# A change to a kernel

A Trainium2 kernel in raw Bass. Each change is traced through the code before it is run; then its result is given, and at the end why.

## The inputs

From the reference program:

~~~python
kernel_name = 'mk_flamingo_gated_d2_seqx_r8_0d72a5'
~~~

The reference program's inputs, by name, type and shape:

~~~text
x: float32 [4, 256, 256]
ctx_1024: float32 [4, 256, 128]
g_xattn: float32 [2]
g_ffn: float32 [2]
L0_xattn_in_proj_w: float32 [256, 128]
L0_xattn_conv_w: float32 [256, 4]
L0_xattn_conv_b: float32 [256]
L0_xattn_x_proj_w: float32 [40, 256]
L0_xattn_dt_proj_w: float32 [256, 8]
L0_xattn_dt_proj_b: float32 [256]
L0_xattn_A_log: float32 [256, 16]
L0_xattn_D: float32 [256]
L0_ffn_w1: float32 [1024, 256]
L0_ffn_w2: float32 [256, 1024]
L1_xattn_Wq: float32 [256, 2048]
L1_xattn_Wk: float32 [128, 2048]
L1_xattn_Wv: float32 [128, 2048]
L1_xattn_Wo: float32 [2048, 256]
L1_xattn_gq: float32 [128]
L1_xattn_gk: float32 [128]
L1_ffn_gate_weight: float32 [8, 256]
L1_ffn_w_gate: float32 [8, 176, 256]
L1_ffn_w_up: float32 [8, 176, 256]
L1_ffn_w_down: float32 [8, 256, 176]
L1_ffn_sw_gate: float32 [352, 256]
L1_ffn_sw_up: float32 [352, 256]
L1_ffn_sw_down: float32 [256, 352]
~~~

## The kernel

This version passes the check below. Parts that the changes do not touch are left out, as marked.

~~~python
from contextlib import ExitStack
import numpy as np
import concourse.bass as bass
from concourse import mybir
F32 = mybir.dt.float32
F32R = mybir.dt.float32r
BF16 = mybir.dt.bfloat16
U32 = mybir.dt.uint32
ALU = mybir.AluOpType
ACT = mybir.ActivationFunctionType
AX = mybir.AxisListType
P = 128
B, S, DM = 4, 256, 256
DC = 128
T = B * S
NT = T // P
DI, NS, TAPS, DR = 256, 16, 4, 8
PAD = 4
CH = P // NS
ST = DI // CH
# ... lines 21 to 37 left out
AT = {
    "piece": -0.12, "piece_T": 2.18, "piece_pow": 0.835,
    "scores": 6.1, "head_max": 6.1, "probs_T": 8.21, "values": 9.81, "project_out": 10.31,
    "f_stat": 2.29, "f_norm": 2.79, "f_quant": 3.26, "f_xqT": 4.35, "f_up": 5.35, "f_square": 6.13, "f_peak": 7.14, "f_scale": 7.8, "f_scale2": 8.55, "f_round": 9.19,
    "f_hT": 9.53, "f_down": 10.2, "second": 2.94, "a_stat": 14.22, "a_xn": 15.22, "a_lnT": 16.53,
# ... lines 43 to 45 left out
    "m_stat": 10.53, "m_xn": 11.7, "m_T": 11.91, "m_route": 12.73, "m_pick": 13.31, "m_weight": 13.75, "m_spread": 14.49, "m_cwT": 15.97,
# ... lines 47 to 50 left out
END = 16 * B + 10.2
def plan():
    def at(base, k, *names):
        return [(base + AT[name], name, k) for name in names]
    for k in range(16 * B):
        if k < 2:
            yield AT["keys0"] + k, "piece", k
        else:
            yield from at(k, k, "piece")
        yield from at(k, k, "piece_T", "piece_pow", "scores", "head_max", "probs_T", "values", "project_out")
    for b in range(B):
        t, x0 = (0, "0") if b == 0 else (16 * (b - 1), "")
        for name in ("f_stat", "f_norm", "f_quant", "f_xqT", "a_stat", "a_xn", "a_lnT"):
            yield t + AT[name + x0], name, b
        for a in range(2):
            for name in ("f_up", "f_square", "f_peak", "f_scale", "f_scale2", "f_round", "f_hT", "f_down"):
                yield t + AT[name + x0] + AT["second" + x0] * a, name, 2 * b + a
        t = 16 * b + 15
        if b < B - 1:
            yield from at(t, b, "m_stat", "m_xn", "m_T", "m_route", "m_pick", "m_weight", "m_spread", "m_cwT")
    for name in ("m_stat", "m_xn", "m_T", "m_route", "m_pick", "m_weight", "m_spread", "m_cwT"):
        yield END + AT[name + "3"], name, B - 1
    for g in range(4):
        yield AT["G0"] + g, "G", g
    for b in range(B):
        yield AT["f_stat0"] + (-.1, .1, .8, .9)[b], "x1", b
    for n in range(5):
        yield AT["w_low0"] + .8 * n, "w_low", n
    yield END - 2, "w_split", 0
    yield END - 1.8, "w_split", 1
    yield END + .6, "w_split", 2
    yield END - 1.5, "x_split", 0
    yield END + AT["x_split1"], "x_split", 1
    for m, (ft, c) in enumerate(ORDER):
        yield from at(END + m, m, "gate", "up", "cw", "down")
# ... lines 86 to 94 stand in the diff
}
def in_order(engine, mine):
    after = AFTER.get(engine, {})
    for _, name, k in sorted(((t + after.get(name, 0), name, k) for t, name, k in plan() if name in mine), key=lambda e: e[0]):
        mine[name](k)
def build(nc, d):
    with ExitStack() as ctx:
        def sb(name, shape, dt=F32):
            return ctx.enter_context(nc.sbuf_tensor(name, shape, dt))
        def sem(name):
            return ctx.enter_context(nc.semaphore(name))
        ps = ctx.enter_context(nc.psum_tensor("ps", [P, 8, 512], F32))
        x = sb("x", [P, NT, DM])
        ctxn = sb("ctxn", [P, NT, DC])
        ctxH = sb("ctxH", [P, B, PAD + S], F32R)
        ctxL = sb("ctxL", [P, B, PAD + S], F32R)
        inT = sb("inT", [P, DI])
        cstage = sb("cstage", [P, 2048])
        u = sb("u", [P, 2, T])
        xp = sb("xp", [P, 2, 2 * P + DR])
        bcz = sb("bcz", [P, 4096])
        rA = sb("rA", [P, 8192], F32R)
        rK = sb("rK", [P, 4096], F32R)
        sel = sb("sel", [P, 8, P], F32R)
        nwin = sb("nwin", [P, 2 * P - CH])
        work = sb("work", [P, 9216])
# ... lines 121 to 126 stand in the diff
        ones = sb("ones", [P, P])
        acol = sb("acol", [P, ST])
        nacol = sb("nacol", [P, ST])
        dtw = sb("dtw", [DR, DI])
        ec = sb("ec", [P, 2, 3])
        gates = sb("gates", [P, 4])
        tg = sb("tg", [P, 4])
        gqk = sb("gqk", [P, 2])
        gkq = sb("gkq", [P, 1])
        st6 = sb("st6", [P, NT, 6])
        mv = sb("mv", [P, NT, 2])
        ve = sb("ve", [P, NT])
        rstd = sb("rstd", [P, NT])
        nb8 = sb("nb8", [P, NT])
# ... lines 141 to 143 left out
        q8 = sb("q8", [P, 10, NT])
# ... lines 145 to 155 left out
        rti = sb("rti", [P, NT, E], U32)
# ... lines 157 to 161 left out
        sz = bcz[:, 2 * T:4 * T].rearrange("p (i l) -> p i l", i=NT)
        XD = rA[:, 0:4096].rearrange("p (s t) -> p s t", s=4)
        XU = rA[:, 4096:8192].rearrange("p (s t) -> p s t", s=4)
        ctxTr = work[:, 0:T]
        selr = work[:, T:2 * T].rearrange("p (j m) -> p j m", j=8)
        dab = [work[:, 2048:3072], cstage[:, 0:1024]]
        dex = [work[:, 3072:4096], cstage[:, 1024:2048]]
        dlt = [work[:, 4096:5120], stage[:, 4096:5120]]
        dre = [work[:, 5120:6144], stage[:, 5120:6144]]
        dtl = work[0:DR, 8192:9216]
        dA = [work[:, i * T:(i + 1) * T] for i in (0, 1)]
        dBu = [work[:, i * T:(i + 1) * T] for i in (2, 3)]
        hb = [work[:, i * T:(i + 1) * T] for i in (4, 5)]
        hC = [work[:, i * T:(i + 1) * T] for i in (6, 7, 8)]
# ... lines 176 to 182 left out
        xl = uf[:, 0:512].rearrange("p (i c) -> p i c", i=2)
        xq = uf[:, 512:768].bitcast(BF16).rearrange("p (i c) -> p i c", i=2)
        xqT = uf[:, 768:1024].bitcast(BF16).rearrange("p (k t) -> p k t", k=2)
        w1q = w12q[:, 0, :].rearrange("p (k f) -> p k f", k=2)
        w2q = w12q[:, 1, :].rearrange("p (k o) -> p k o", k=FT0)
        Wqr = stage[:, 0:4096]
        Wkr = cstage[:, 0:2048]
        WqH = rA[:, 0:4096].rearrange("p (k n) -> p k n", k=2)
        WqL = rA[:, 4096:8192].rearrange("p (k n) -> p k n", k=2)
        WkH, WkL = rK[:, 0:2048], rK[:, 2048:4096]
        WvT = stage[:, 4096:6144].rearrange("p (h c) -> p h c", c=DC)
        kT = stage[:, 0:3072].rearrange("p (g h t) -> p g h t", g=RING, h=GRP)
        qT = stage[:, 3072:6144].rearrange("p (g h t) -> p g h t", g=RING, h=GRP)
# ... lines 196 to 202 stand in the diff
        xmL = rA[:, 2048:4096].rearrange("p (k t) -> p k t", k=2)
        wr = [bcz[:, 768 * i:768 * i + 768] for i in range(4)]
        wH = [rA[:, 4096:4864], rA[:, 5632:6400], rA[:, 7168:7936]]
        wL = [rA[:, 4864:5632], rA[:, 6400:7168], sel[:, :, :].rearrange("p j m -> p (j m)")[:, 0:768]]
        hH = [rK[:, 1024 * i:1024 * i + 512] for i in range(3)]
        hL = [rK[:, 1024 * i + 512:1024 * i + 1024] for i in range(3)]
        sg = [work[:, 512 * i:512 * i + 512] for i in range(2)]
        hm = [work[:, 1024 + 512 * i:1536 + 512 * i] for i in range(2)]
        yo = [work[:, 2048 + 512 * i:2560 + 512 * i].rearrange("p (i c) -> p i c", i=2) for i in range(4)]
        xm = work[:, 7936:8448].rearrange("p (i c) -> p i c", i=2)
        cwHL = work[:, 8448:8576].rearrange("p (i m) -> p i m", i=2)
        rt = work[:, 8576:8960].rearrange("p (i a e) -> p i a e", i=NT, a=6)
        xmf = cstage[:, :].rearrange("p (k t) -> p k t", k=2)
        cwTf = uf[0:64, 1024:2048]
        esel = xT[0:64].rearrange("p a b k t -> p (a b k t)")[:, 0:FTR * P]
        cwT = rK[0:64, 3072:4096]
        s = {}
        for name in ("ld_ctxT ld_wc ld_x ld_sel ld_xp ld_small ld_w ld_ctxn ld_wq ld_wk ld_wo ld_wv ld_moe0 ld_moe1 ld_moe2 "
                     "ld_moe3 ld_esel ld_out dve_chain "
                     "pool_init ctx_split conv_w sel_ready conv_done u_done zstat zpow znb sz_done xproj_done "
                     "dtl_evac bc_evac dpre_done dabs drelu dexp done_1p dln ddelta dhi_done dlo_done "
# ... lines 224 to 232 stand in the diff
        block = ctx.enter_context(nc.Block())
        @block.sync
        def _(sp):
            sp.dma_start(inT[:, :], d["inT"]).then_inc(s["ld_wc"], 16)
            sp.dma_start(cstage[:, 0:1024], d["cw"].partition_broadcast(P)).then_inc(s["ld_wc"], 16)
            sp.dma_start(ctxTr, d["ctxT"]).then_inc(s["ld_ctxT"], 16)
            sp.dma_start(ec[:, :, :], d["ec"]).then_inc(s["ld_small"], 16)
            sp.dma_start(gates[:, :], d["gates"].partition_broadcast(P)).then_inc(s["ld_small"], 16)
            sp.dma_start(x[:, :, :], d["x"].rearrange("b (h p) c -> p (b h) c", p=P)).then_inc(s["ld_x"], 16)
            sp.dma_start(xp[:, :, :], d["xp"]).then_inc(s["ld_xp"], 16)
            sp.dma_start(dtw[:, :], d["dtw"]).then_inc(s["ld_small"], 16)
            sp.dma_start(acol[:, :], d["acol"]).then_inc(s["ld_small"], 16)
            sp.dma_start(gqk[:, :], d["gqk"]).then_inc(s["ld_small"], 16)
            sp.dma_start(selr, d["sel"]).then_inc(s["ld_sel"], 16)
# ... lines 247 to 250 left out
            sp.dma_start(ctxn[:, :, :], d["ctx"].rearrange("b (h p) c -> p (b h) c", p=P)).then_inc(s["ld_ctxn"], 16)
            sp.dma_start(gw[:, :, :], d["gw"]).then_inc(s["ld_ctxn"], 16)
            sp.dma_start(iota8[:, :], d["iota8"]).then_inc(s["ld_ctxn"], 16)
            sp.dma_start(G[:, :, :].rearrange("p h o -> p (h o)"), d["Wo"]).then_inc(s["ld_wo"], 16)
# ... lines 255 to 258 left out
            sp.wait_ge(s["yT_done"], 2 * B)
            sp.dma_start(stage[:, 4096:6144], d["WvT"]).then_inc(s["ld_wv"], 16)
            sp.wait_ge(s["x2_done"], NT)
# ... lines 262 to 265 left out
            for b in range(B):
                sp.wait_ge(s["out_done"], 2 * b + 2)
                sp.dma_start(d["out"][b].rearrange("(h p) c -> p h c", p=P), yo[b]).then_inc(s["ld_out"], 16)
            sp.wait_ge(s["ld_out"], 16 * B)
# ... lines 270 to 273 left out
        def three(pe, out, pairs):
            terms = [(a, r) for aH, aL, rH, rL in pairs for a, r in ((aH, rH), (aH, rL), (aL, rH))]
            for n, (a, r) in enumerate(terms):
                last = pe.matmul(out, a, r, start=(n == 0), stop=(n == len(terms) - 1))
            return last
        @block.tensor
        def _(pe):
# ... lines 281 to 283 left out
            for et in range(2):
                for hf in range(2):
                    w_ = slice(et * P, et * P + P)
                    for z, (aw, r) in enumerate(((wcH, ctxH), (wcH, ctxL), (wcL, ctxH))):
# ... lines 288 to 291 left out
                        for j in range(TAPS):
                            c0 = PAD - (TAPS - 1) + j
                            last = pe.matmul(ps[:, 2 * et + hf, :], aw[:, j, w_], r[:, 2 * hf:2 * hf + 2, c0:c0 + S],
# ... lines 295 to 320 left out
            def nsum(t):
# ... lines 322 to 325 left out
                for hf in range(2):
                    if t == ST - 1:
# ... lines 328 to 330 left out
                    if t == ST - 1 or hf == 1:
                        last.then_inc(s["nsum_done"], 1)
            pe.wait_ge(s["sel_ready"], 1)
            for t in range(ST):
# ... lines 335 to 339 left out
                for hf in range(2):
                    last = pe.matmul(ps[:, hf, :], sel[:, j, :], XD[:, g, 512 * hf:512 * hf + 512], start=True, stop=True)
# ... lines 342 to 346 left out
                for hf in range(2):
                    last = pe.matmul(ps[:, 2 + 2 * (t % 2) + hf, :], sel[:, j, :], XU[:, g, 512 * hf:512 * hf + 512],
                                     start=True, stop=True)
                last.then_inc(s["ubc_done"], 1)
                if t >= NSUM_LAG:
                    nsum(t - NSUM_LAG)
            for t in range(ST - NSUM_LAG, ST):
                nsum(t)
            pe.wait_ge(s["exp_done"], ST)
            pe.wait_ge(s["dbu_done"], ST)
            pe.wait_ge(s["yg_done"], 1)
            for et in range(2):
                for b in range(B):
                    if et == 1:
                        pe.wait_ge(s["yg_done"], b + 2)
                    for lh in range(2):
                        last = pe.transpose(ps[:, b, lh * DM + et * P:lh * DM + et * P + P],
                                            yg[:, et, b * S + lh * P:b * S + lh * P + P], ident[:, :])
# ... lines 365 to 369 left out
            def f_xqT(b):
                pe.wait_ge(s["fq"], b + 1)
                take(7, "fqT_evac", b + 1)
                for k in range(2):
                    for i in range(2):
                        last = pe.transpose(ps[:, 7, :].bitcast(BF16)[:, k * S + i * P:k * S + i * P + P],
                                            xq[:, i, k * P:k * P + P], identb[:, :])
                last.then_inc(s["fqT_done"], 1)
            def f_up(i):
# ... lines 379 to 392 left out
            def f_down(i):
                pe.wait_ge(s["fT_evac"], i + 1)
                take(6, "x2_done", i + 1)
# ... lines 396 to 398 left out
            def value_out(g):
                if g == 0:
                    pe.wait_ge(s["ld_wo"], 16)
                    pe.wait_ge(s["ld_wv"], 16)
                    pe.wait_ge(s["x1_done"], B)
                for n in (2 * g, 2 * g + 1):
                    if n >= 2:
                        pe.wait_ge(s["G_evac"], n - 1)
                    for a in range(2):
                        last = pe.matmul(ps[:, 4 + n % 2, a * DM:(a + 1) * DM], WvT[:, 2 * n + a, :], G[:, 2 * n + a, :],
                                         start=True, stop=True)
                    last.then_inc(s["G_done"], 1)
            def a_lnT(b):
                pe.wait_ge(s["axn"], 2 * b + 2)
                take(7, "axTL", b + 1)
                for k in range(2):
                    for i in range(2):
                        last = pe.transpose(ps[:, 7, k * S + i * P:k * S + i * P + P], xn[:, i, k * P:k * P + P], ident[:, :])
                last.then_inc(s["axT_done"], 1)
            def piece(p):
# ... lines 419 to 423 left out
                if kind < 2:
                    if p == 0:
                        pe.wait_ge(s["wk_split"], 2)
                    a_ = slice(PAD + tt * P, PAD + tt * P + P)
                    pairs = [(ctxH[:, b, a_], ctxL[:, b, a_], WkH[:, n_], WkL[:, n_])]
                else:
                    pe.wait_ge(s["axTH"], b + 1)
                    pe.wait_ge(s["axTL"], b + 1)
                    pe.wait_ge(s["wqh"], 4)
                    pe.wait_ge(s["wql"], 4)
                    a_ = slice(tt * P, tt * P + P)
                    pairs = [(xT[:, b % 2, 0, k, a_], xT[:, b % 2, 1, k, a_], WqH[:, k, n_], WqL[:, k, n_]) for k in range(2)]
                three(pe, ps[:, 6, :], pairs).then_inc(s["piece_done"], 1)
            def piece_T(p):
# ... lines 438 to 442 left out
                for a in range(GRP):
                    last = pe.transpose(ps[:, 7, a * P:a * P + P], praw[p % 4][:, a * P:a * P + P], ident[:, :])
                last.then_inc(s["pT_done"], 1)
            def scores(n):
                G_, a = divmod(n, GRP)
                if a == 0:
                    pe.wait_ge(s["pT_evac"], 4 * G_ + 4)
                if n >= 2:
                    pe.wait_ge(s["exps"], 2 * (n - 1))
                for qt in range(2):
                    last = pe.matmul(ps[:, n % 2, qt * S:qt * S + S], qT[:, G_ % RING, a, qt * P:qt * P + P],
                                     kT[:, G_ % RING, a, :], start=True, stop=True)
                last.then_inc(s["sc_done"], 1)
# ... lines 456 to 462 stand in the diff
                                            Pb[n % 4][:, qt, kt * P:kt * P + P], ident[:, :])
                last.then_inc(s["PT_done"], 1)
            def values(n):
# ... lines 466 to 478 stand in the diff
                if h == 0 and b >= 1:
                    pe.wait_ge(s["x3_done"], b)
                for qt in range(2):
                    last = pe.matmul(ps[:, 5, qt * DM:qt * DM + DM], Us[n % 3][:, qt * P:qt * P + P], G[:, h, :],
                                     start=(h == 0 and qt == 0), stop=(h == H - 1), skip_group_check=True)
                last.then_inc(s["y_done"], 1)
            def m_T(b):
                pe.wait_ge(s["mxn"], 2 * b + 2)
                take(7, "mxT_evac", b + 1)
                for k in range(2):
                    for i in range(2):
                        last = pe.transpose(ps[:, 7, k * S + i * P:k * S + i * P + P], xm[:, i, k * P:k * P + P], ident[:, :])
                last.then_inc(s["mxT_done"], 1)
            def m_route(b):
# ... lines 493 to 505 left out
            def product(m, which, bank):
# ... lines 507 to 509 left out
                return three(pe, ps[0:rows, bank, :],
# ... lines 511 to 513 left out
            def gate(m):
                ft, c = ORDER[m]
                if m == 0:
                    pe.wait_ge(s["U_evac"], 16 * B)
                    pe.wait_ge(s["x3_done"], B)
                    pe.wait_ge(s["raw_done"], 16 * B)
# ... lines 520 to 528 left out
                if m >= 1:
                    pe.wait_ge(s["m1_done"], m)
                product(m, 1, 5).then_inc(s["up_mm"], 1)
            def cw(m):
                ft, c = ORDER[m]
                t_ = slice(c * 512, c * 512 + 512)
                if ft < FTR:
                    pe.wait_ge(s["cwc"], c + 1)
                    if m >= 1:
                        pe.wait_ge(s["m2_done"], m)
                    pe.matmul(ps[:, 6, :], esel[:, ft * P:ft * P + P], cwT[:, t_], start=True, stop=True).then_inc(s["cw_mm"], 1)
            def down(m):
                ft, c = ORDER[m]
                rows = min(P, FALL - ft * P)
# ... lines 543 to 549 stand in the diff
                    terms = ((hH[m % 3], wH[ft % FIRST]), (hH[m % 3], wL[ft % FIRST]), (hL[m % 3], wH[ft % FIRST]))
                    for z, (a, w) in enumerate(terms):
                        last = pe.matmul(ps[:, i // 2, (i % 2) * DM:(i % 2) * DM + DM], a[0:rows, a_], w[0:rows, 512:768],
                                         start=(ft == 0 and z == 0 and i % 2 == 0), stop=(ft == FT - 1 and z == 2),
                                         skip_group_check=True)
                last.then_inc(s["down_done"], 1)
            mine = dict(piece=piece, scores=scores, piece_T=piece_T, probs_T=probs_T, project_out=project_out, values=values,
                        f_xqT=f_xqT, f_up=f_up, f_hT=f_hT, f_down=f_down, G=value_out, a_lnT=a_lnT, m_T=m_T, m_route=m_route,
                        m_cwT=m_cwT, gate=gate, up=up, cw=cw, down=down)
            in_order("pe", mine)
        @block.scalar
        def _(act):
            act.wait_ge(s["ld_ctxT"], 16)
            act.copy(ctxH[:, :, PAD:], ctxTr.rearrange("p (b l) -> p b l", b=B)).then_inc(s["ctx_split"], 1)
# ... lines 564 to 566 left out
            act.copy(identb[:, :], ident[:, :]).then_inc(s["gate_done"], 1)
# ... lines 568 to 578 left out
            act.copy(dtl, ps[0:DR, 0:2, :].rearrange("p a n -> p (a n)")).then_inc(s["dtl_evac"], 1)
# ... lines 580 to 598 left out
            def soft_hi(part):
# ... lines 600 to 603 left out
                act.copy(XD[r_, 2 * et + half, c_], dlt[et][r_, c_]).then_inc(s["dhi_done"], 1)
                act.wait_ge(s["ddelta"], 2 * c + 2)
                act.copy(XU[r_, 2 * et + half, c_], dab[et][r_, c_]).then_inc(s["dhi_done"], 1)
# ... lines 607 to 612 left out
            act.copy(Bs, ps[:, 6:8, :].rearrange("p a n -> p (a n)")).then_inc(s["bc_evac"], 1)
# ... lines 614 to 616 left out
            act.copy(Cs, ps[:, 6:8, :].rearrange("p a n -> p (a n)")).then_inc(s["bc_evac"], 1)
# ... lines 618 to 620 left out
            for t in range(ST):
# ... lines 622 to 624 left out
                act.activation(dA[t % 2].rearrange("p (b l) -> p b l", b=B)[:, :, 1:S],
                               ps[:, 0:2, :].rearrange("p a (b l) -> p (a b) l", b=2)[:, :, 1:S], ACT.Exp,
# ... lines 627 to 639 left out
            def f_up(i):
# ... lines 641 to 644 left out
                    act.wait_ge(s["mm1_done"], 2 * i + n + 1)
                    act.activation(g1[:, 512 * n:512 * n + 512], ps[:, 6 + n, :], ACT.Gelu, scale=q8[:, 6, i:i + 1]
                                   ).then_inc(s["g1_done"], 1)
                act.wait_ge(s["g1_done"], 2 * i + 2)
                if i >= 2:
                    act.wait_ge(s["fhq"], i - 1)
                act.activation(g2[i % 2], g1, ACT.Gelu).then_inc(s["fact"], 1)
            def f_square(i):
                act.wait_ge(s["fact"], 2 * i + 1)
                act.activation(g1, g2[i % 2], ACT.Square, accum_out=q8[:, 7, i:i + 1]).then_inc(s["fact"], 1)
            def value_out(g):
                for n in (2 * g, 2 * g + 1):
                    act.wait_ge(s["G_done"], n + 1)
# ... lines 658 to 665 stand in the diff
            def a_lnT(b):
                act.wait_ge(s["axT_done"], b + 1)
                if b >= 2:
                    act.wait_ge(s["piece_done"], 16 * (b - 1))
                act.copy(xT[:, b % 2, 0, :, :].rearrange("p k t -> p (k t)"), ps[:, 7, :]).then_inc(s["axTH"], 1)
            def piece(p):
                act.wait_ge(s["piece_done"], p + 1)
                if p >= 4:
                    act.wait_ge(s["pT_done"], p - 3)
                    act.wait_ge(s["psq_done"], p - 3)
                act.copy(praw[p % 4], ps[:, 6, :]).then_inc(s["raw_done"], 1)
            def softmax(n):
                act.wait_ge(s["hmax"], 2 * n + 2)
                if n >= 4:
                    act.wait_ge(s["PT_done"], n - 3)
                for qt in range(2):
                    act.activation(Pb[n % 4][:, qt, :], ps[:, n % 2, qt * S:qt * S + S], ACT.Exp,
                                   bias=hs[:, n % 4, 2 + qt:3 + qt], scale=rq[:, (n // GRP) % RING, n % GRP, qt:qt + 1],
                                   accum_out=hs[:, n % 4, 4 + qt:5 + qt]).then_inc(s["exps"], 1)
            def PT_half(n):
# ... lines 686 to 692 stand in the diff
                    act.activation(rt[:, i, 0, :], ps[:, 7, i * E:i * E + E], ACT.Exp, bias=rt[:, i, 4, 0:1],
                                   accum_out=rt[:, i, 4, 1:2]).then_inc(s["rexp"], 1)
            def x_split(c):
                act.wait_ge(s["mxT_evac"], 2 * c + 2)
                act.wait_ge(s["piece_done"], 16 * B)
                for k in range(2):
                    act.copy(xmH[:, k, c * 512:c * 512 + 512], xmf[:, k, c * 512:c * 512 + 512]).then_inc(s["xmh"], 1)
            def w_split(ft):
                act.wait_ge(s[f"ld_moe{ft % 4}"], 16 * (ft // 4 + 1))
                act.wait_ge(s["piece_done"], 16 * B)
                if ft >= FIRST:
                    act.wait_ge(s["down_done"], ORDER.index((ft - FIRST, 1)) + 1)
                act.copy(wH[ft % FIRST], wr[ft % 4]).then_inc(s["wsplit"], 1)
            def silu(m):
                rows = min(P, FALL - ORDER[m][0] * P)
                act.wait_ge(s["gate_mm"], m + 1)
                if m == 0:
                    act.wait_ge(s["pT_done"], 16 * B)
                    act.wait_ge(s["psq_done"], 16 * B)
# ... lines 712 to 714 left out
            def hidden_hi(m):
# ... lines 716 to 722 left out
                act.copy(hH[m % 3][0:rows, :], hm[m % 2][0:rows, :]).then_inc(s["hH_done"], 1)
            mine = dict(piece=piece, scores=softmax, probs_T=PT_half, f_stat=f_stat, f_up=f_up, f_square=f_square, G=value_out, a_lnT=a_lnT,
                        m_route=m_route, x_split=x_split, w_split=w_split, gate=silu, cw=hidden_hi)
            in_order("act", mine)
        @block.vector
        def _(dve):
# ... lines 729 to 738 left out
            dve.tensor_tensor(ctxL[:, :, PAD:], ctxTr.rearrange("p (b l) -> p b l", b=B), ctxH[:, :, PAD:].bitcast(F32), ALU.subtract
                              ).then_inc(s["ctx_split"], 1)
            dve.wait_ge(s["conv_w"], 2)
            dve.tensor_tensor(wcL, wc, wcH.bitcast(F32), ALU.subtract).then_inc(s["conv_w"], 1)
# ... lines 743 to 753 left out
            stats(range(NT), "zstat", 0)
# ... lines 755 to 757 left out
            dve.tensor_copy(sel[:, :, :], selr).then_inc(s["sel_ready"], 1)
# ... lines 759 to 775 left out
            def soft_1p(c):
                et, c_ = SOFT[c]
                dve.wait_ge(s["done_1p"], c + 1)
                link(dve.scalar_tensor_tensor(dex[et][:, c_], dab[et][:, c_], 1.0, dex[et][:, c_], ALU.subtract, ALU.subtract))
                dve.wait_ge(s["drelu"], c + 1)
                link(dve.tensor_tensor(dex[et][:, c_], dre[et][:, c_], dex[et][:, c_], ALU.subtract))
# ... lines 782 to 787 left out
            def soft_lo(part):
# ... lines 789 to 793 left out
                dve.tensor_tensor(XD[o_, 2 * et + half, c_], dlt[et][r_, c_], XD[r_, 2 * et + half, c_].bitcast(F32),
                                  ALU.subtract).then_inc(s["dlo_done"], 1)
                dve.wait_ge(s["ddelta"], 2 * c + 2)
                dve.wait_ge(s["dhi_done"], 2 * part + 2)
                dve.tensor_tensor(XU[o_, 2 * et + half, c_], dab[et][r_, c_], XU[r_, 2 * et + half, c_].bitcast(F32),
                                  ALU.subtract).then_inc(s["dlo_done"], 1)
# ... lines 800 to 808 left out
            def dbu(t):
                dve.wait_ge(s["ubc_done"], t + 1)
# ... lines 811 to 817 left out
            def y_last(b):
                c_ = slice(b * S, b * S + S)
                dve.wait_ge(s["nsum_done"], ST + b // 2)
                dve.scalar_tensor_tensor(yg[:, 1, c_], u[:, 1, c_], ec[:, 1, 2:3], ps[:, 6 + b // 2, (b % 2) * S:(b % 2) * S + S],
# ... lines 822 to 829 left out
            def y_gate(et):
                dve.wait_ge(s["yevac"], et + 1)
                dve.wait_ge(s["sz_done"], NT)
                ygv = yg[:, et, :].rearrange("p (b l) -> p b l", b=B)
                dve.tensor_tensor(ygv, ygv, sz.rearrange("p (b h) l -> p h b l", h=2)[:, et], ALU.mult).then_inc(s["yg_done"], 1)
            dbu(0)
            for t in range(ST):
                if t + 1 < ST:
# ... lines 838 to 854 left out
            def x1(b):
# ... lines 856 to 858 left out
                dve.wait_ge(s["yT_done"], B + b + 1)
                x_ = x[:, 2 * b:2 * b + 2, :].rearrange("p i c -> p (i c)")
                dve.scalar_tensor_tensor(x_, ps[:, b, :], tg[:, 0:1], x_, ALU.mult, ALU.add).then_inc(s["x1_done"], 1)
            def f_stat(b):
# ... lines 863 to 865 left out
            def f_norm(b):
# ... lines 867 to 870 left out
                for i in range(2):
                    dve.tensor_scalar(xl[:, i, :], x[:, 2 * b + i, :], mv[:, 2 * b + i, 0:1], rstd[:, 2 * b + i:2 * b + i + 1],
                                      ALU.subtract, ALU.mult).then_inc(s["fxl"], 1)
# ... lines 874 to 881 left out
            def f_quant(b):
                z = slice(2 * b, 2 * b + 2)
                if b == 0:
                    link(dve.tensor_scalar(k2[:, :], mw[:, 1:2], tg[:, 1:2], 1.0 / 127.0, ALU.mult, ALU.mult))
                dve.wait_ge(s["fxl"], 2 * b + 2)
                link(dve.tensor_reduce(q8[:, 2, z], xl, AX.X, ALU.max, apply_absolute_value=True))
                dve.wait_ge(s["fpow"], 2 * b + 2)
                row_scales(q8[:, 1, z], q8[:, 2, z], z, DM)
                row_steps(q8[:, 1, z], z, DM)
                dve.tensor_scalar(q8[:, 6, z], q8[:, 3, z], mw[:, 0:1], 1.0 / 127.0, ALU.mult, ALU.mult).then_inc(s["fscale"], 1)
                for i in range(2):
                    link(dve.tensor_scalar(xl[:, i, :], xl[:, i, :], q8[:, 5, 2 * b + i:2 * b + i + 1], MAGIC, ALU.mult, ALU.add))
                dve.tensor_scalar(xq.rearrange("p i c -> p (i c)"), xl.rearrange("p i c -> p (i c)"), MAGIC, None, ALU.subtract
                                  ).then_inc(s["fq"], 1)
            def w_low(n):
                if n == 0:
# ... lines 898 to 903 stand in the diff
                    dve.wait_ge(s["wqh"], n)
                    dve.tensor_tensor(WqL[:, k, 1024 * c:1024 * c + 1024], Wqr[:, 1024 * (n - 1):1024 * n],
                                      WqH[:, k, 1024 * c:1024 * c + 1024].bitcast(F32), ALU.subtract).then_inc(s["wql"], 1)
            def f_xqT(b):
                dve.wait_ge(s["fqT_done"], b + 1)
                dve.tensor_copy(xqT.rearrange("p k t -> p (k t)"), ps[:, 7, :].bitcast(BF16)[:, 0:512]).then_inc(s["fqT_evac"], 1)
            def f_peak(i):
                dve.wait_ge(s["fact"], 2 * i + 1)
                link(dve.tensor_reduce(q8[:, 2, i:i + 1], g2[i % 2], AX.X, ALU.max, apply_absolute_value=True))
            def f_scale(i):
                i_ = slice(i, i + 1)
                dve.wait_ge(s["fpow2"], i + 1)
                row_scales(q8[:, 8, i_], q8[:, 2, i_], i_, INNER)
# ... lines 917 to 920 left out
            def f_round(i):
# ... lines 922 to 924 left out
                dve.tensor_scalar(hq, g2[i % 2], MAGIC, None, ALU.subtract).then_inc(s["fhq"], 1)
# ... lines 926 to 928 left out
            def f_down(i):
                dve.wait_ge(s["mm2_done"], i + 1)
                dve.scalar_tensor_tensor(x[:, i, :], ps[:, 6, 0:DM], q8[:, 9, i:i + 1], x[:, i, :], ALU.mult, ALU.add
                                         ).then_inc(s["x2_done"], 1)
            def a_ln(b):
                dve.wait_ge(s["x2_done"], 2 * b + 2)
                stats(range(2 * b, 2 * b + 2), "aln", 5 * b)
            def a_xn(b):
                dve.wait_ge(s["apow"], b + 1)
                for i in range(2):
                    dve.tensor_scalar(xn[:, i, :], x[:, 2 * b + i, :], mv[:, 2 * b + i, 0:1], rstd[:, 2 * b + i:2 * b + i + 1],
                                      ALU.subtract, ALU.mult).then_inc(s["axn"], 1)
            def a_lnT(b):
                dve.wait_ge(s["axTH"], b + 1)
                dve.tensor_tensor(xT[:, b % 2, 1, :, :].rearrange("p k t -> p (k t)"), ps[:, 7, :],
                                  xT[:, b % 2, 0, :, :].rearrange("p k t -> p (k t)").bitcast(F32), ALU.subtract
                                  ).then_inc(s["axTL"], 1)
            def piece_stats(p):
                dve.wait_ge(s["psq_done"], p + 1)
                if p >= 4:
                    dve.wait_ge(s["prv_done"], p - 3)
                dve.tensor_reduce(rr[:, p % 4, :], psq[p % 2].rearrange("p (a c) -> p a c", a=GRP), AX.X, ALU.add
                                  ).then_inc(s["prs"], 1)
                dve.wait_ge(s["prs"], 2 * p + 1)
                dve.tensor_scalar(rr[:, p % 4, :], rr[:, p % 4, :], 1.0 / P, EPS, ALU.mult, ALU.add).then_inc(s["prs"], 1)
            def piece_evac(p):
# ... lines 955 to 958 left out
                if G_ >= RING:
                    dve.wait_ge(s["sc_done"], GRP * (G_ - RING + 1))
                if p == 0:
                    dve.wait_ge(s["wql"], 4)
                    dve.wait_ge(s["G_done"], H // 2)
                if kind < 2:
                    dve.tensor_scalar(dst, src, gkq[:, 0:1], None, ALU.mult).then_inc(s["pT_evac"], 1)
                else:
                    dve.tensor_copy(dst, src).then_inc(s["pT_evac"], 1)
            def head_max(n):
                dve.wait_ge(s["sc_done"], n + 1)
                if n >= 4:
                    dve.wait_ge(s["pnorm_done"], n - 3)
                dve.tensor_reduce(hs[:, n % 4, 0:2], ps[:, n % 2, :].rearrange("p (a k) -> p a k", a=2), AX.X, ALU.max
                                  ).then_inc(s["hmax"], 1)
                dve.wait_ge(s["hmax"], 2 * n + 1)
                if n % GRP == 0:
                    dve.wait_ge(s["prv_done"], 4 * (n // GRP) + 4)
                dve.scalar_tensor_tensor(hs[:, n % 4, 2:4], hs[:, n % 4, 0:2], -1.0, rq[:, (n // GRP) % RING, n % GRP, :],
                                         ALU.mult, ALU.mult).then_inc(s["hmax"], 1)
# ... lines 979 to 984 stand in the diff
                    dve.wait_ge(s["y_done"], n - 2)
                dve.tensor_copy(Us[n % 3], ps[:, 4, 0:S]).then_inc(s["U_evac"], 1)
            def x3(b):
                dve.wait_ge(s["y_done"], H * (b + 1))
                x_ = x[:, 2 * b:2 * b + 2, :].rearrange("p i c -> p (i c)")
                dve.scalar_tensor_tensor(x_, ps[:, 5, :], tg[:, 2:3], x_, ALU.mult, ALU.add).then_inc(s["x3_done"], 1)
            def y_ready(n):
                if n % H == H - 1:
                    x3(n // H)
            def m_ln(b):
                dve.wait_ge(s["x3_done"], b + 1)
                stats(range(2 * b, 2 * b + 2), "mln", 5 * b)
            def m_xn(b):
                dve.wait_ge(s["mpow"], b + 1)
                for i in range(2):
                    dve.tensor_scalar(xm[:, i, :], x[:, 2 * b + i, :], mv[:, 2 * b + i, 0:1], rstd[:, 2 * b + i:2 * b + i + 1],
                                      ALU.subtract, ALU.mult).then_inc(s["mxn"], 1)
            def m_T(b):
                dve.wait_ge(s["mxT_done"], b + 1)
                dve.tensor_copy(xmf[:, :, b * S:b * S + S], ps[:, 7, :].rearrange("p (k t) -> p k t", k=2)).then_inc(s["mxT_evac"], 1)
            def m_route(b):
# ... lines 1006 to 1025 left out
            def m_spread(b):
# ... lines 1027 to 1036 left out
                dve.tensor_tensor(cwHL[:, :, 32:32 + E], rt[:, z, 5, :], cwR[:, :, :].bitcast(F32), ALU.subtract
                                  ).then_inc(s["cw_ready"], 1)
            def m_cwT(b):
                dve.wait_ge(s["cwT_done"], b + 1)
                dve.tensor_copy(cwTf[:, b * S:b * S + S], ps[0:64, 7, 0:S]).then_inc(s["cwT_evac"], 1)
                if b == 1:
                    dve.wait_ge(s["cwT_evac"], 2)
                if b == B - 1:
                    dve.wait_ge(s["cwT_evac"], B)
                    dve.tensor_copy(cwT[:, 512:1024], cwTf[:, 512:1024]).then_inc(s["cwc"], 1)
            def x_split(c):
                for k in range(2):
                    dve.wait_ge(s["xmh"], 2 * c + k + 1)
                    dve.tensor_tensor(xmL[:, k, c * 512:c * 512 + 512], xmf[:, k, c * 512:c * 512 + 512],
                                      xmH[:, k, c * 512:c * 512 + 512].bitcast(F32), ALU.subtract).then_inc(s["xml"], 1)
                if c == 0:
                    dve.wait_ge(s["piece_done"], 16 * B)
                    dve.tensor_copy(cwT[:, 0:512], cwTf[:, 0:512]).then_inc(s["cwc"], 1)
            def w_split(ft):
                dve.wait_ge(s["wsplit"], ft + 1)
                dve.tensor_tensor(wL[ft % FIRST], wr[ft % 4], wH[ft % FIRST].bitcast(F32), ALU.subtract).then_inc(s["wsplitL"], 1)
            def gated(m):
                rows = min(P, FALL - ORDER[m][0] * P)
                dve.wait_ge(s["silu_done"], m + 1)
                dve.wait_ge(s["up_mm"], m + 1)
                if m >= 2:
                    dve.wait_ge(s["hL_done"], m - 1)
                    dve.wait_ge(s["hH_done"], m - 1)
                ins = dve.tensor_tensor(hm[m % 2][0:rows, :], ps[0:rows, 5, :], sg[m % 2][0:rows, :], ALU.mult)
                ins.then_inc(s["m1_done"], 1)
            def weighted(m):
                rows = min(P, FALL - ORDER[m][0] * P)
                hm_ = hm[m % 2][0:rows, :]
                if m < 2 * FTR:
# ... lines 1071 to 1077 stand in the diff
                        w_split=w_split, up=gated, cw=weighted)
            in_order("dve", mine)
            for b in range(B):
                dve.wait_ge(s["down_done"], 2 * FT - 1 + b // 2)
                for i in range(2):
                    dve.scalar_tensor_tensor(yo[b][:, i, :], ps[:, b, i * DM:i * DM + DM], tg[:, 3:4], x[:, 2 * b + i, :],
                                             ALU.mult, ALU.add).then_inc(s["out_done"], 1)
        @block.gpsimd
        def _(pool):
            pool.memset(ctxH[:, :, 0:PAD].bitcast(F32), 0.0).then_inc(s["pool_init"], 1)
            pool.memset(ctxL[:, :, 0:PAD].bitcast(F32), 0.0).then_inc(s["pool_init"], 1)
            pool.memset(phalf[:, :], 0.5).then_inc(s["pool_init"], 1)
            pool.memset(nhalf[:, :], -0.5).then_inc(s["pool_init"], 1)
            pool.memset(nmagic[:, :], -MAGIC).then_inc(s["pool_init"], 1)
            pool.memset(ones[:, :], 1.0).then_inc(s["pool_init"], 1)
            pool.wait_ge(s["pool_init"], 6)
            pool.wait_ge(s["zstat"], 2 * NT + 1)
            pool.tensor_tensor(rstd[:, :], ve[:, :], nhalf[:, 0:NT], ALU.pow).then_inc(s["zpow"], 1)
            pool.wait_ge(s["sel_ready"], 1)
            pool.wait_ge(s["ctx_split"], 2)
            for i in range(2):
                pool.memset(dA[i].rearrange("p (b l) -> p b l", b=B)[:, :, 0:1], 0.0).then_inc(s["pool_init"], 1)
# ... lines 1100 to 1103 left out
            for t in range(ST):
# ... lines 1105 to 1107 left out
                if t < ST - 1:
# ... lines 1109 to 1113 left out
            pool.wait_ge(s["sz_done"], NT)
            def f_stat(b):
# ... lines 1116 to 1133 left out
            def square(p):
                pool.wait_ge(s["raw_done"], p + 1)
                if p >= 2:
                    pool.wait_ge(s["prs"], 2 * (p - 2) + 1)
                pool.tensor_tensor(psq[p % 2], praw[p % 4], praw[p % 4], ALU.mult).then_inc(s["psq_done"], 1)
            def piece_pow(p):
                G_, kind = divmod(p, 4)
                pool.wait_ge(s["prs"], 2 * p + 2)
                if kind >= 2:
                    if G_ >= RING:
                        pool.wait_ge(s["exps"], 2 * GRP * (G_ - RING + 1))
# ... lines 1145 to 1147 left out
                pool.tensor_tensor(dst, rr[:, p % 4, :], nhalf[:, 0:GRP], ALU.pow).then_inc(s["prv_done"], 1)
                if kind < 2:
                    pool.wait_ge(s["prv_done"], p + 1)
# ... lines 1151 to 1153 left out
            def normalise(n):
                pool.wait_ge(s["hrec"], n + 1)
                pool.tensor_tensor(Pb[n % 4], Pb[n % 4], hs[:, n % 4, 6:8].unsqueeze(2).to_broadcast([P, 2, S]), ALU.mult
                                   ).then_inc(s["pnorm_done"], 1)
            def w_split(ft):
                if ft == 0:
                    pool.wait_ge(s["piece_done"], 16 * B)
                    pool.dma_start(esel, d["esel"]).then_inc(s["ld_esel"], 16)
            def expert(m):
                rows = min(P, FALL - ORDER[m][0] * P)
                pool.wait_ge(s["hH_done"], m + 1)
                pool.tensor_tensor(hL[m % 3][0:rows, :], hm[m % 2][0:rows, :], hH[m % 3][0:rows, :].bitcast(F32), ALU.subtract
                                   ).then_inc(s["hL_done"], 1)
            mine = dict(piece=square, piece_pow=piece_pow, scores=normalise, f_stat=f_stat, f_norm=f_norm2, f_peak=f_chain,
                        a_stat=a_ln, m_stat=m_ln, w_split=w_split, cw=expert)
            in_order("pool", mine)
def kernel(**inputs):
    import concourse.bacc as bacc
# ... lines 1172 to 1177 left out
    sel = np.stack([(p % 64 == 8 * j + m // NS) for j in range(8)], 1).astype(np.float32)
# ... lines 1179 to 1197 left out
    alog = a["L0_xattn_A_log"].reshape(ST, P).T
    arrays = {
        "x": a["x"], "ctx": a["ctx_1024"],
        "ctxT": c(a["ctx_1024"].reshape(T, DC).T),
        "inT": c(a["L0_xattn_in_proj_w"].T),
        "cw": c(a["L0_xattn_conv_w"].T.reshape(-1)),
        "ec": c(np.stack([a["L0_xattn_conv_b"], a["L0_xattn_dt_proj_b"], a["L0_xattn_D"]], 1).reshape(2, P, 3).transpose(1, 0, 2)),
        "gates": c(np.array([a["g_xattn"][0], a["g_ffn"][0], a["g_xattn"][1], a["g_ffn"][1]])),
        "xp": c(xpT), "dtw": c(a["L0_xattn_dt_proj_w"].T), "acol": c(alog),
        "gqk": c(np.stack([a["L1_xattn_gq"], a["L1_xattn_gk"]], 1)),
        "sel": sel, "nwin": nwin, "ident": np.eye(P, dtype=np.float32),
        "w1": c(rows(a["L0_ffn_w1"].T, 2).reshape(P, -1)), "w2": c(rows(a["L0_ffn_w2"].T, FT0).reshape(P, -1)),
        "Wq": c(rows(a["L1_xattn_Wq"], 2).reshape(P, -1)), "Wk": a["L1_xattn_Wk"],
        "WvT": c(a["L1_xattn_Wv"].reshape(DC, H, P).transpose(2, 1, 0).reshape(P, -1)),
        "Wo": c(rows(a["L1_xattn_Wo"], H).reshape(P, -1)),
# ... lines 1213 to 1219 stand in the diff
    r_ = run_bass_kernel_spmd(nc, [{"in_" + n: v for n, v in arrays.items()}], core_ids=[0])
    return r_.results[0]["out"]
~~~

## The check

Each version is built for the chip and then run in the instruction-level simulator with its race detector on. The run must end, and the outputs must be finite and agree with the reference within bounds. A version can fail by a data race, a semaphore race, a deadlock, NaN or inf, wrong values, a read of memory that it has not written, or a refusal by the build. The simulator fills memory that was never written with NaN and refuses most reads of bytes that still belong to an earlier tile.

## Change 1, to the kernel above

~~~diff
--- before.py
+++ after.py
@@ -86,9 +86,9 @@
         if c == 1 and ft + FIRST < FT:
             yield from at(END + m, ft + FIRST, "w_split")
 AFTER = {
-    "act": {"piece": 0.13, "scores": 0.4, "probs_T": 0.5, "f_up": 0.22, "f_stat": -0.28, "G": 0.69, "a_lnT": 0.35, "m_route": -0.17,
+    "act": {"piece": 0.13, "scores": 0.4, "probs_T": 0.5, "f_up": 0.22, "f_stat": -0.28, "G": 0.69, "a_lnT": 0.35, "m_route": 0.1,
             "x_split": 0.06, "w_split": 0.25, "gate": 0.55, "cw": 0.4},
-    "dve": {"piece": 0.65, "head_max": 0.2, "scores": 0.715, "piece_T": 0.13, "values": 0.39, "project_out": 0.08, "f_xqT": 0.1,
+    "dve": {"piece": 0.65, "head_max": 0.2, "scores": 0.715, "probs_T": 0.7, "piece_T": 0.13, "values": 0.39, "project_out": 0.08, "f_xqT": 0.1,
             "f_hT": 0.16, "f_down": 0.32, "a_lnT": 0, "m_T": 0.23, "m_route": 0.38, "m_cwT": -0.15, "x_split": 0.6, "w_split": 0.03,
             "up": 0.315, "cw": 0.16},
     "pool": {"f_norm": 0.02, "piece": 0.19, "scores": 1.24, "cw": 0.5, "f_peak": 0.12, "f_stat": -0.05, "a_stat": 0.14, "m_stat": 0.58},
@@ -121,6 +121,8 @@
         stage = sb("stage", [P, 6144])
         w12q = sb("w12q", [P, 2, 2048], BF16)
         G = sb("G", [P, H, DM])
+        PTr = sb("PTr", [P, 5, 512], F32R)
+        ctxnL = sb("ctxnL", [P, NT, DC], F32R)
         xT = sb("xT", [P, 2, 2, 2, S], F32R)
         ident = sb("ident", [P, P])
         identb = sb("identb", [P, P], BF16)
@@ -196,7 +198,9 @@
         praw = [work[:, 512 * i:512 * i + 512] for i in range(4)]
         psq = [work[:, 2048 + 512 * i:2560 + 512 * i] for i in range(2)]
         Pb = [work[:, 3072 + 512 * i:3584 + 512 * i].rearrange("p (q k) -> p q k", q=2) for i in range(4)]
-        PT = [work[:, 5120 + 512 * i:5632 + 512 * i].rearrange("p (k q) -> p k q", k=2) for i in range(3)]
+        PTH = [PTr[:, i, :].rearrange("p (k q) -> p k q", k=2) for i in range(3)]
+        PTL = [PTr[:, 3 + i, :].rearrange("p (k q) -> p k q", k=2) for i in range(2)]
+        ctxnH = sel
         Us = [work[:, 6656 + 256 * i:6912 + 256 * i] for i in range(3)]
         xn = work[:, 7424:7936].rearrange("p (i c) -> p i c", i=2)
         xmH = rA[:, 0:2048].rearrange("p (k t) -> p k t", k=2)
@@ -224,9 +228,9 @@
                      "wabs wsum_done iw_done round0 round1 wq_done nacol_done gate_done "
                      "dbc_done ubc_done exp_done dbu_done scan_done hc_done nsum_done yevac yg_done yT_done x1_done "
                      "fst fpow fnorm fxl fscale fq fqT_done fqT_evac mm1_done g1_done fact fpow2 fhq fT_done fT_evac mm2_done "
-                     "x2_done prs prv_done G_done G_evac wk_split wqh wql "
+                     "x2_done cn_split prs prv_done G_done G_evac wk_split wqh wql "
                      "aln apow axn axT_done axTH axTL piece_done raw_done psq_done pnorm pT_done pT_evac "
-                     "sc_done hmax exps hrec pnorm_done PT_done PT_evac U_done U_evac y_done x3_done "
+                     "sc_done hmax exps hrec pnorm_done PT_done PT_high PT_low U_done U_evac y_done x3_done "
                      "mln mpow mxn mxT_done mxT_evac cwz rl_done rneg rexp cw_ready cwT_done cwT_evac cwc xmh xml wsplit wsplitL "
                      "gate_mm up_mm cw_mm silu_done m1_done m2_done hH_done hL_done down_done out_done").split():
             s[name] = sem(name)
@@ -456,7 +460,7 @@
             def probs_T(n):
                 pe.wait_ge(s["pnorm_done"], n + 1)
                 if n >= 2:
-                    pe.wait_ge(s["PT_evac"], n - 1)
+                    pe.wait_ge(s["PT_low"], n - 1)
                 for kt in range(2):
                     for qt in range(2):
                         last = pe.transpose(ps[:, 2 + n % 2, kt * S + qt * P:kt * S + qt * P + P],
@@ -466,13 +470,13 @@
                 b = n // H
                 if n == 0:
                     pe.wait_ge(s["G_evac"], H // 2)
-                    pe.wait_ge(s["ld_ctxn"], 48)
-                pe.wait_ge(s["PT_evac"], n + 1)
+                    pe.wait_ge(s["cn_split"], 2)
+                pe.wait_ge(s["PT_high"], n + 1)
+                pe.wait_ge(s["PT_low"], n + 1)
                 if n >= 1:
                     pe.wait_ge(s["U_evac"], n)
-                for kt in range(2):
-                    last = pe.matmul(ps[:, 4, 0:S], ctxn[:, 2 * b + kt, :], PT[n % 3][:, kt, :], start=(kt == 0), stop=(kt == 1))
-                last.then_inc(s["U_done"], 1)
+                three(pe, ps[:, 4, 0:S], [(ctxnH[:, 2 * b + kt, :], ctxnL[:, 2 * b + kt, :], PTH[n % 3][:, kt, :], PTL[n % 2][:, kt, :])
+                                          for kt in range(2)]).then_inc(s["U_done"], 1)
             def project_out(n):
                 b, h = divmod(n, H)
                 pe.wait_ge(s["U_evac"], n + 1)
@@ -543,7 +547,7 @@
                 pe.wait_ge(s["hL_done"], m + 1)
                 if m == 0:
                     pe.wait_ge(s["exps"], 2 * 16 * B)
-                    pe.wait_ge(s["PT_evac"], 16 * B)
+                    pe.wait_ge(s["PT_low"], 16 * B)
                 for tt in range(4):
                     i = 4 * c + tt
                     a_ = slice(tt * P, tt * P + P)
@@ -658,8 +662,10 @@
                     act.copy(G[:, 2 * n:2 * n + 2, :].rearrange("p a n -> p (a n)"), ps[:, 4 + n % 2, :]).then_inc(s["G_evac"], 1)
             def f_stat(b):
                 if b == 0:
+                    act.wait_ge(s["ld_ctxn"], 48)
+                    act.wait_ge(s["ubc_done"], ST)
+                    act.copy(ctxnH[:, :, :], ctxn[:, :, :]).then_inc(s["cn_split"], 1)
                     act.wait_ge(s["ld_wq"], 16)
-                    act.wait_ge(s["ubc_done"], ST)
                     for n in range(4):
                         k, c = divmod(n, 2)
                         act.copy(WqH[:, k, 1024 * c:1024 * c + 1024], Wqr[:, 1024 * n:1024 * n + 1024]).then_inc(s["wqh"], 1)
@@ -686,7 +692,7 @@
                 act.wait_ge(s["PT_done"], n + 1)
                 if n >= 3:
                     act.wait_ge(s["U_done"], n - 2)
-                act.copy(PT[n % 3].rearrange("p k q -> p (k q)"), ps[:, 2 + n % 2, :]).then_inc(s["PT_evac"], 1)
+                act.copy(PTH[n % 3].rearrange("p k q -> p (k q)"), ps[:, 2 + n % 2, :]).then_inc(s["PT_high"], 1)
             def m_route(b):
                 act.wait_ge(s["rneg"], 2 * b + 2)
                 for i in range(2 * b, 2 * b + 2):
@@ -898,6 +904,8 @@
                     dve.wait_ge(s["ld_wk"], 16)
                     link(dve.tensor_copy(WkH, Wkr))
                     dve.tensor_tensor(WkL, Wkr, WkH.bitcast(F32), ALU.subtract).then_inc(s["wk_split"], 2)
+                    dve.wait_ge(s["cn_split"], 1)
+                    dve.tensor_tensor(ctxnL[:, :, :], ctxn[:, :, :], ctxnH[:, :, :].bitcast(F32), ALU.subtract).then_inc(s["cn_split"], 1)
                     link(dve.tensor_scalar(gkq[:, :], gqk[:, 0:1], gqk[:, 1:2], float(P) ** -0.5, ALU.mult, ALU.mult))
                 else:
                     k, c = divmod(n - 1, 2)
@@ -979,6 +987,12 @@
             def head_recip(n):
                 dve.wait_ge(s["exps"], 2 * n + 2)
                 dve.reciprocal(hs[:, n % 4, 6:8], hs[:, n % 4, 4:6]).then_inc(s["hrec"], 1)
+            def PT_low(n):
+                dve.wait_ge(s["PT_high"], n + 1)
+                if n >= 2:
+                    dve.wait_ge(s["U_done"], n - 1)
+                dve.tensor_tensor(PTL[n % 2].rearrange("p k q -> p (k q)"), ps[:, 2 + n % 2, :],
+                                  PTH[n % 3].rearrange("p k q -> p (k q)").bitcast(F32), ALU.subtract).then_inc(s["PT_low"], 1)
             def U_out(n):
                 dve.wait_ge(s["U_done"], n + 1)
                 if n >= 3:
@@ -1071,7 +1085,7 @@
                     dve.wait_ge(s["m1_done"], m + 1)
                     dve.wait_ge(s["cw_mm"], m + 1)
                     dve.tensor_tensor(hm_, ps[0:rows, 6, :], hm_, ALU.mult).then_inc(s["m2_done"], 1)
-            mine = dict(x1=x1, piece=piece_stats, head_max=head_max, scores=head_recip, piece_T=piece_evac, values=U_out,
+            mine = dict(x1=x1, piece=piece_stats, head_max=head_max, scores=head_recip, probs_T=PT_low, piece_T=piece_evac, values=U_out,
                         project_out=y_ready, f_stat=f_stat, f_norm=f_norm, w_low=w_low, f_quant=f_quant, f_xqT=f_xqT, f_peak=f_peak,
                         f_scale=f_scale, f_scale2=f_scale2, f_round=f_round, f_hT=f_hT, f_down=f_down, a_stat=a_ln, a_xn=a_xn, a_lnT=a_lnT,
                         m_stat=m_ln, m_xn=m_xn, m_T=m_T, m_route=m_route, m_pick=m_pick, m_weight=m_weight, m_spread=m_spread, m_cwT=m_cwT, x_split=x_split,
@@ -1213,7 +1227,7 @@
         "gw": c(rows(a["L1_ffn_gate_weight"].T, 2)), "iota8": np.tile(np.arange(E, dtype=np.float32), (P, 1)),
         "moe": moe, "esel": esel,
     }
-    nc = bacc.Bacc("TRN2", target_bir_lowering=False, num_devices=1)
+    nc = bacc.Bacc("TRN2", target_bir_lowering=False, num_devices=1, dynamic_dma_scratch_size=2048)
     d = {n: nc.dram_tensor("in_" + n, v.shape, mybir.dt.from_np(v.dtype), kind="ExternalInput").ap() for n, v in arrays.items()}
     d["out"] = nc.dram_tensor("out", (B, S, DM), F32, kind="ExternalOutput").ap()
     build(nc, d)
~~~

### Trace

1. Hunks in order.
 - `AFTER`: ACT `m_route` offset -0.17 becomes 0.1; a DVE offset `"probs_T": 0.7` is added.
 - Buffers: `PTr` [P,5,512] F32R and `ctxnL` [P,8,128] F32R are added.
 - Views: `PT` in `work[5120:6656]` is replaced by `PTH` (3 slots), `PTL` (2 slots) and `ctxnH = sel`.
 - Semaphores: `cn_split`, `PT_high`, `PT_low` come in and `PT_evac` goes.
 - PE: `probs_T`, `values` and `down` wait on the new names; `values` becomes six `three` matmuls into bank 4.
 - ACT: `f_stat(0)` writes `ctxnH`; `PT_half` writes `PTH`.
 - DVE: `w_low(0)` writes `ctxnL`; the new `PT_low` reads bank 2+n%2; it is added to `mine`.
 - Builder: `dynamic_dma_scratch_size=2048`.

2. Space. `PTr` is 5*512*4 = 10240 bytes per partition and `ctxnL` is 8*128*4 = 4096, together 14336. The Trainium skill's SBUF page gives the descriptor scratch as 16 KiB per partition; 16384-2048 = 14336. Growth and saving cancel to the byte, so the total does not exceed that of the passing version. Is 2048 enough for the Pool queue? The printed Pool DMA is `pool.dma_start(esel, d["esel"])`: 64 partitions, one row each of at most 8 KiB (`esel` is a slice of the 2048 elements of `xT`). That is a small number of descriptors. The exact capacity rule of the builder is not printed; nothing shown points to an overflow.

3. `ctxnH = sel`. `sel` is [P,8,P] F32R, and ctxn is [P,NT=8,DC=128], so shapes agree. Who still reads `sel`? PE's loop over ST=32 trips reads `sel[:, j, :]` for both the XD and XU broadcasts; the XU one ends in `last.then_inc(s["ubc_done"], 1)`. ACT now does `act.wait_ge(s["ubc_done"], ST)` before the copy. The XD matmul of trip 31 is issued earlier on PE, and the TensorE page states that matmuls start and complete in program order. Reads of `sel` are over.
 The source: three DMAs increment `ld_ctxn` by 16, and ACT waits for 48, so all of `ctxn` has landed.

4. Does a later writer of `sel` overrun the readers? `wL[2]` is `sel[...][:, 0:768]`, written by DVE `w_split(2)` at END+0.6+0.03 = 74.83. The last reader is `values(63)`. DVE `U_out(63)` stands at 63+9.81+0.39 = 73.2 and waits `U_done` >= 64. It precedes `w_split(2)` in DVE's own stream, so the write cannot start before the last matmul finished. `w_split(0)` and `w_split(1)` write `wL[0]`, `wL[1]` in `rA` instead.

5. `cn_split`. ACT increments once; DVE waits >= 1, then increments; PE waits >= 2. DVE's own increment follows its wait, so 1 can only be ACT's and 2 needs both. `values(0)` waits 2 and later values follow it on PE. No ambiguity.
 Can DVE's new wait in `w_low(0)` block what ACT needs before `f_stat(0)`? `wk_split` is raised before the wait, so PE's wait for it in `piece(0)` is not held. `w_low(1)` already waited on `wqh` from the same ACT function. `f_stat(0)` needs loads and `ubc_done`, which belongs to PE's part before `in_order`. The keys `f_stat0`, `w_low0` and `G0` are left out, so the exact interleaving with `value_out` cannot be replayed; PE's `value_out(0)` needs `x1_done` 4, which places it after `f_stat0`+.9 in any sensible schedule. The SP lines 247-250 are left out too; no printed SP wait before the ctxn load depends on ACT.

6. Slots of `PTH`. n=0,1,2 write slots 0,1,2 freely. n=3 writes slot 0 after `U_done` >= 1, so `values(0)` has finished. DVE also read slot 0 in `PT_low(0)`; `values(0)` waited `PT_low` >= 1, so that read is over as well. n=63 writes slot 0 after `U_done` >= 61, that is `values(60)`, slot 0. Agrees.
 `PTL`: n=2 writes slot 0 after `U_done` >= 1 (`values(0)`); n=63 writes slot 1 after 62 (`values(61)`). Agrees. PE `values(n)` waits both `PT_high` and `PT_low` >= n+1, so nothing is read unwritten.

7. PSUM banks 2 and 3. The PSUM page says two engines on one bank and quadrant at once is an error, reads included. ACT reads bank 2+n%2, then raises `PT_high`; DVE waits `PT_high` >= n+1 before reading. PE `probs_T(n)` waits `PT_low` >= n-1, hence `PT_low(n-2)` complete, the former user of the same bank. For n=2 that is 1: `PT_low(0)`. `down(0)` waits `PT_low` >= 64 before it and the later `down` calls rewrite banks 0-3. All three engines take turns.

8. Operand legality. `PT_low` has one PSUM input and one SBUF input, out in SBUF F32R; VectorE permits at most one tensor input from PSUM. The six matmuls take F32R on both sides, all written as F32R outputs by `act.copy` or `tensor_tensor`. Output [128,256] fp32 fits bank 4. `start` falls on the first, `stop` on the sixth, and both kt pairs accumulate.

9. Deadlock by key order. PT_low(n) stands at n+8.91. It needs ACT `PT_half` at n+8.71 and PE `values(n-2)` at n+7.81; consumers are `values(n)` at n+9.81 and `probs_T(n+2)` at n+10.21. All rise. The danger lies in edges that fall in key:
 - ACT `m_route(b)` waits `rneg`, whose producer is in left-out lines, presumably DVE `m_route` at +0.38. With t=16b+15, ACT stands at 16b+27.83 and DVE at 16b+28.11. `PT_low(16b+19)` stands at 16b+27.91 and needs `PT_half(16b+19)` at 16b+27.71. ACT at the old -0.17 would be 27.56, before that `PT_half`, closing a cycle. At 27.83 `PT_half` is ahead, so no cycle remains.
 - DVE `a_lnT` at 16.53 waits ACT at 16.88. Between them ACT runs `PT_half(8)` at 16.71, which needs `probs_T(8)` (16.21) and so `PT_low(6)` at 14.91, earlier on DVE.
 - DVE `w_split(0)` at 72.23 waits ACT at 72.45; `PT_low(63)` at 71.91 is ahead of it.

10. Later move of ACT `m_route`: does an ACT item now ahead of it need `rexp`? Only `PT_half` has a key between 27.56 and 27.83, and it needs banks 2/3 and PE `probs_T` at 27.21, ahead of PE `m_route` at 27.73. No.

11. Left names. `PT_evac` no longer exists; every printed use is replaced, and untouched lines are said to be unaffected. The semaphore list grows by two, far from 256.

12. Values. High and low parts with three products give `values` the same split the passing code uses in `piece` and `gate`; accuracy does not fall.

Weighing: no fault found. The riskiest new access is `PT_low` reading bank 2+n%2 behind ACT, closed by `dve.wait_ge(s["PT_high"], n + 1)` together with PE's `pe.wait_ge(s["PT_low"], n - 1)`; the riskiest order is ACT `m_route`, closed by its 0.1 offset. The forecast is a pass, with the unseen early keys and scratch capacity as the remaining doubt.

Verdict before the run: it passes the check (chance of passing: 86 in 100).

### Result

The version passed the check. It also gave the right result on a Trainium2 chip.

## Why change 1 passed

A near version deadlocked:

~~~text
DeadlockException: Deadlock detected!
simulate(): machine quiescent with 17 timeline(s) still parked — deadlock:
  Core 0: ACT waits for DVE, DVE waits for ACT.
  Core 0: ACT is stuck at I-4555 (Activation, kernel.py:699): rneg (Sem216) is 0 and must be >= 2. DVE I-6427 (TensorReduce, kernel.py:1023) would add 1, but comes 2 instructions after I-6424, where DVE is stuck; 7 more instructions would add to it.
  Core 0: DVE is stuck at I-6424 (EventSemaphore, just before kernel.py:994): PT_high (Sem203) is 19 and must be >= 20. ACT I-4559 (TensorCopy, kernel.py:695) would add 1, but comes 3 instructions after I-4555, where ACT is stuck; 44 more instructions would add to it.
[cut]
~~~

From that version to this one:

~~~diff
--- before.py
+++ after.py
@@ -87,5 +87,5 @@
             yield from at(END + m, ft + FIRST, "w_split")
 AFTER = {
-    "act": {"piece": 0.13, "scores": 0.4, "probs_T": 0.5, "f_up": 0.22, "f_stat": -0.28, "G": 0.69, "a_lnT": 0.35, "m_route": -0.17,
+    "act": {"piece": 0.13, "scores": 0.4, "probs_T": 0.5, "f_up": 0.22, "f_stat": -0.28, "G": 0.69, "a_lnT": 0.35, "m_route": 0.1,
             "x_split": 0.06, "w_split": 0.25, "gate": 0.55, "cw": 0.4},
     "dve": {"piece": 0.65, "head_max": 0.2, "scores": 0.715, "probs_T": 0.7, "piece_T": 0.13, "values": 0.39, "project_out": 0.08, "f_xqT": 0.1,
~~~

The fragile place is the order of the in-order ACT and DVE streams around the new `PT_low`. For b < 3, DVE's `PT_low(16b+19)` has key 16b+27.91 and waits for ACT's `PT_half(16b+19)` at 16b+27.71. DVE's `m_route(b)` follows at 16b+28.11, and ACT's `m_route(b)` waits for its `rneg`.

With the near version's `"m_route": -0.17`, ACT's `m_route(b)` stood at 27.56+16b, ahead of that `PT_half`. The message shows the cycle for b = 0. ACT is stuck because `rneg` "is 0 and must be >= 2", and the DVE TensorReduce that would add 1 lies behind the DVE stop. DVE is stuck because `PT_high` "is 19 and must be >= 20", which is n = 19, and the ACT TensorCopy that would add 1 lies behind ACT's stop.

The value 0.1 moves ACT's `m_route(b)` to 27.83+16b, behind `PT_half`, and breaks the cycle. That value is the whole difference between the two versions. The deciding rule is in the code: `in_order` sorts each engine's work by key, so no wait may need work that its own stream has placed behind it. The original kernel also had -0.17, but there no printed DVE item waits directly for ACT's `PT_half`; `U_out(16b+19)` depends on it only through PE's `values`, and its key, 16b+29.2, is behind DVE's `m_route(b)`.

The trace in hindsight. Step 9 decided it: it computed 27.56, 27.71, 27.83, 27.91 and 28.11 and named the cycle that the near version's message then showed. Four steps rested on unseen lines or a guess. Step 2 took the old scratch size from the skill page and could not see the builder's capacity rule. Step 9 took the producer of `rneg` as "presumably" DVE's `m_route`; the message confirms a DVE TensorReduce. It replayed only b < 3, since the key `m_route3` is left out. Step 5 leaned on "any sensible schedule". Step 12's "accuracy does not fall" was not shown, as `three` drops the low-by-low product. Step 11's "far from 256" is loose: the message numbers `rneg` as Sem216, and 19 names follow it in the list. The pass settles the early keys, the last `m_route` and the scratch size of 2048 for this run; the chip run gave the right result.

To carry over. When a change gives one in-order engine stream a new wait on another, list the waits that run the opposite way and compare the sort keys of all four items, with real numbers, for a cycle.
